# Dense 27-column packing of the transposed features, with each Gram PSUM buffer evacuated by a single engine through overlapping row blocks

A Trainium2 kernel in raw Bass, reviewed for correctness before it was run.

## The reference

~~~python
import numpy as np
import jax
import jax.numpy as jnp
def _softmax(x, axis=-1):
    return jax.nn.softmax(x, axis=axis)
def _gelu(x):
    return jax.nn.gelu(x, approximate=True)
def _silu(x):
    return jax.nn.silu(x)
def _sigmoid(x):
    return jax.nn.sigmoid(x)
def _layernorm(x, axis=-1, eps=1e-05):
    m = jnp.mean(x, axis=axis, keepdims=True)
    v = jnp.var(x, axis=axis, keepdims=True)
    return (x - m) / jnp.sqrt(v + eps)
def _scatter_add(tgt, idx, src, axis=0):
    return tgt.at[idx].add(src)
def _segment_sum(src, seg, n):
    return jax.ops.segment_sum(src, seg, n)
kernel_name = 'mk_rec_standalone_d1_rec_r8_b642ab'
def setup_inputs(seed: int=0):
    np.random.seed(seed)
    _w = jnp.asarray
    def _rec_inputs():
        import jax
        import jax.numpy as jnp
        _rk = jax.random.key(seed)
        r_embeddings = 8.78143e-05 + 1.00007 * jax.random.normal(jax.random.fold_in(_rk, 1), (2048, 27, 128), jnp.float32)
        return r_embeddings
    r_embeddings = _rec_inputs()
    def _L0_rec_setup():
        import jax, jax.numpy as jnp
        import numpy as np
        NUM_FEATURES = 27
        FEATURE_DIM = 128
        BATCH = 2048
        _TRIU_I, _TRIU_J = np.triu_indices(NUM_FEATURES, k=1)
        key = jax.random.key(seed)
        embeddings = jax.random.normal(key, (BATCH, NUM_FEATURES, FEATURE_DIM), dtype=jnp.float32)
        return {'embeddings': embeddings}
    _L0_rec_all = _L0_rec_setup()
    _L0_rec_in = {k: v for k, v in _L0_rec_all.items() if k in ()}
    del _L0_rec_all
    return {'r_embeddings': r_embeddings}
def reference(r_embeddings):
    import jax
    import jax.numpy as jnp
    def _L0_rec_ref(embeddings):
        import jax, jax.numpy as jnp
        import numpy as np
        NUM_FEATURES = 27
        FEATURE_DIM = 128
        BATCH = 2048
        _TRIU_I, _TRIU_J = np.triu_indices(NUM_FEATURES, k=1)
        B = embeddings.shape[0]
        interactions = jnp.einsum('bfd,bgd->bfg', embeddings, embeddings)
        flat_interactions = interactions[:, _TRIU_I, _TRIU_J]
        flat_embeddings = embeddings.reshape(B, -1)
        return jnp.concatenate([flat_embeddings, flat_interactions], axis=1)
    y = _L0_rec_ref(r_embeddings)
    return y
_drawn_inputs = setup_inputs
def setup_inputs(seed=0):
    import zlib
    import numpy as np
    out = dict(_drawn_inputs(seed))
    spreads = {}
    factors = {}
    for name, (base, spread) in spreads.items():
        noise = np.random.default_rng([zlib.crc32(name.encode()), seed]).standard_normal(out[name].shape)
        drawn = base * np.exp(spread * noise) if base else spread * noise
        out[name] = jnp.asarray(drawn.astype(out[name].dtype))
    for name, factor in factors.items():
        out[name] = (out[name] * factor).astype(out[name].dtype)
    return out
~~~

## The kernel before

This version passed the check below.

~~~python
from contextlib import ExitStack
import concourse.bass as bass
from concourse import mybir
F32 = mybir.dt.float32
ALU = mybir.AluOpType
P = 128
QUAD = 32
GROUP = P // QUAD
TILES_PER_SUPER = 4
BANK = 512
def build(nc, x, out):
    batches, feats, dim = x.shape
    assert dim == P and feats <= QUAD and batches % (P * TILES_PER_SUPER) == 0
    flat = feats * dim
    n_pairs = feats * (feats - 1) // 2
    firsts = feats - 1
    used = P - QUAD + firsts
    supers = batches // (P * TILES_PER_SUPER)
    assert supers >= 2
    groups = P // GROUP
    units = 4
    gram_unit = groups // units
    assert gram_unit * P == 2 * BANK
    tr_cut = [(feats * u + units - 1) // units for u in range(units + 1)]
    turn_cut = [(firsts * u + units - 1) // units for u in range(units + 1)]
    pair_at = [f * firsts - f * (f - 1) // 2 for f in range(feats)]
    fills = TILES_PER_SUPER * units + units
    with ExitStack() as ctx:
        def sb(name, shape):
            return ctx.enter_context(nc.sbuf_tensor(name, shape, F32))
        def sem(name):
            return ctx.enter_context(nc.semaphore(name))
        ident = sb("ident", [P, P])
        tile_x = [sb(f"tile_x{s}", [P, feats, dim]) for s in range(TILES_PER_SUPER)]
        xT = [sb(f"xT{s}", [P, P, QUAD]) for s in range(2)]
        gram = sb("gram", [P, TILES_PER_SUPER * groups, firsts])
        pairs = sb("pairs", [P, GROUP, n_pairs])
        tr_ps = [ctx.enter_context(nc.psum_tensor(f"tr_ps{s}", [P, 2, BANK // P, P], F32)) for s in range(2)]
        gram_ps = [ctx.enter_context(nc.psum_tensor(f"gram_ps{s}", [P, gram_unit, P], F32)) for s in range(2)]
        ident_zero = sem("ident_zero")
        consts_ready = sem("consts_ready")
        first_chunk = [sem(f"first_chunk{u}") for u in range(units)]
        x_loaded = [sem(f"x_loaded{s}") for s in range(TILES_PER_SUPER)]
        x_stored = [sem(f"x_stored{s}") for s in range(TILES_PER_SUPER)]
        tr_filled = sem("tr_filled")
        tr_copied = [sem(f"tr_copied{s}") for s in range(2)]
        gram_filled = sem("gram_filled")
        gram_copied = [sem(f"gram_copied{s}") for s in range(2)]
        pairs_stored = sem("pairs_stored")
        last_pairs_stored = sem("last_pairs_stored")
        pairs_free = sem("pairs_free")
        def rows(ap, tile):
            return ap[bass.ds(tile * P, P)]
        def halves(u):
            f0, f1 = tr_cut[u], tr_cut[u + 1]
            mid = f0 + (f1 - f0) // 2
            return (f0, mid), (mid, f1)
        def tr_fill(i, pos):
            return pos % 2, fills // 2 * i + pos // 2
        def turn_pos(final):
            return TILES_PER_SUPER * units if final else fills + 1
        def wait_pairs(eng, i, final):
            for u in (units - 2, units - 1):
                slot, uses = tr_fill(i, turn_pos(final) + u)
                eng.wait_ge(tr_copied[slot], 2 * (uses + 1))
        def pair_rows(i):
            dst = out[bass.ds(i * (P * TILES_PER_SUPER), P * TILES_PER_SUPER)]
            return dst.rearrange("(t b) n -> t b n", b=GROUP)[:, :, flat:flat + n_pairs]
        block = ctx.enter_context(nc.Block())
        @block.sync
        def _(sp):
            def load(tile, slot):
                sp.dma_start(tile_x[slot][:], rows(x, tile)).then_inc(x_loaded[slot], 16)
            def store(tile, slot):
                dst = rows(out, tile)[:, 0:flat].rearrange("p (f d) -> p f d", f=feats)
                sp.dma_start(dst, tile_x[slot][:]).then_inc(x_stored[slot], 16)
            for u in range(units):
                f0, f1 = tr_cut[u], tr_cut[u + 1]
                sp.dma_start(tile_x[0][:, f0:f1, :], x[0:P, f0:f1, :]).then_inc(first_chunk[u], 16)
            for s in range(1, TILES_PER_SUPER):
                load(s, s)
            for u in range(units):
                sp.wait_ge(first_chunk[u], 16)
            store(0, 0)
            with sp.Fori(0, supers - 1) as i:
                for m in range(1, TILES_PER_SUPER + 1):
                    slot, before = m % TILES_PER_SUPER, m - 1
                    sp.wait_ge(x_loaded[slot], 16 * i + 16)
                    store(4 * i + m, slot)
                    sp.wait_ge(tr_filled, fills * i + 4 * before + 4)
                    sp.wait_ge(x_stored[before], 16 * i + 16)
                    load(4 * i + m + 3, before)
            for m in range(1, TILES_PER_SUPER):
                sp.wait_ge(x_loaded[m], 16 * supers)
                store(4 * (supers - 1) + m, m)
            wait_pairs(sp, supers - 1, True)
            sp.dma_start(pair_rows(supers - 1), pairs[:]).then_inc(last_pairs_stored, 16)
            sp.wait_ge(last_pairs_stored, 16)
            for s in range(TILES_PER_SUPER):
                sp.wait_ge(x_stored[s], 16 * supers)
        @block.gpsimd
        def _(pool):
            nc.gpsimd.memset(ident[:], 0.0).then_inc(ident_zero, 1)
            pool.wait_ge(ident_zero, 1)
            nc.gpsimd.affine_select(out=ident[:], in_=ident[:], compare_op=ALU.not_equal, fill=1.0, base=0,
                                    pattern=[[-1, P]], channel_multiplier=1).then_inc(consts_ready, 1)
            for s in range(2):
                nc.gpsimd.memset(xT[s][:, :, feats:QUAD], 0.0).then_inc(consts_ready, 1)
            pool.sem_inc(pairs_free, 1)
            with pool.Fori(0, supers - 1) as i:
                wait_pairs(pool, i, False)
                pool.dma_start(pair_rows(i), pairs[:]).then_inc(pairs_stored, 16)
                pool.wait_ge(pairs_stored, 16 * i + 16)
                pool.sem_inc(pairs_free, 1)
        @block.tensor
        def _(pe):
            def transpose_unit(i, m, u):
                slot, uses = tr_fill(i, 4 * m + u)
                s = m % TILES_PER_SUPER
                pe.wait_ge(tr_copied[slot], 2 * uses)
                for half, (f0, f1) in enumerate(halves(u)):
                    for f in range(f0, f1):
                        last = nc.tensor.transpose(tr_ps[slot][:, half, f - f0, :], tile_x[s][:, f, :], ident[:])
                last.then_inc(tr_filled, 1)
            def gram_products(i, m, u):
                slot = u % 2
                pe.wait_ge(gram_copied[slot], 2 * (2 * (4 * i + m) + u // 2))
                src = xT[m % 2]
                for q in range(gram_unit):
                    b0 = (u * gram_unit + q) * GROUP
                    four = src[:, b0:b0 + GROUP, :]
                    last = nc.tensor.matmul(gram_ps[slot][0:used, q, 0:GROUP * firsts],
                                            four.rearrange("p b f -> p (b f)")[:, 1:1 + used],
                                            four[:, :, 0:firsts],
                                            start=True, stop=True)
                last.then_inc(gram_filled, 1)
            def wait_xT(i, m):
                for u in (units - 2, units - 1):
                    slot, uses = tr_fill(i, 4 * m + u)
                    pe.wait_ge(tr_copied[slot], 2 * (uses + 1))
            def turn_unit(i, u, final):
                slot, uses = tr_fill(i, turn_pos(final) + u)
                pe.wait_ge(tr_copied[slot], 2 * uses)
                for f in range(turn_cut[u], turn_cut[u + 1]):
                    n = f - turn_cut[u]
                    last = nc.tensor.transpose(tr_ps[slot][:, n // 4, n % 4, 0:used], gram[0:used, :, f],
                                               ident[0:used, 0:used])
                last.then_inc(tr_filled, 1)
            def supertile(i, final):
                for m in range(TILES_PER_SUPER):
                    for u in range(units):
                        if (m, u) >= (0, 2):
                            if u == 0:
                                wait_xT(i, m)
                            gram_products(i, m, u)
                        if (m, u) < (0, 1):
                            continue
                        ahead, v = m + 1 + (u + 1) // units, (u + 1) % units
                        if final and ahead >= TILES_PER_SUPER:
                            continue
                        if v == 0:
                            s = ahead % TILES_PER_SUPER
                            arrived = 16 * (ahead // TILES_PER_SUPER) + (0 if s == 0 else 16)
                            pe.wait_ge(x_loaded[s], 16 * i + arrived)
                        transpose_unit(i, ahead, v)
                if not final:
                    wait_xT(i, TILES_PER_SUPER)
                    gram_products(i, TILES_PER_SUPER, 0)
                for slot in range(2):
                    pe.wait_ge(gram_copied[slot], 2 * (2 * TILES_PER_SUPER * (i + 1)))
                for u in range(units):
                    turn_unit(i, u, final)
                if not final:
                    transpose_unit(i + 1, 1, 1)
                    gram_products(i, TILES_PER_SUPER, 1)
            pe.wait_ge(consts_ready, 3)
            for u in range(units):
                pe.wait_ge(first_chunk[u], 16)
                transpose_unit(0, 0, u)
            wait_xT(0, 0)
            gram_products(0, 0, 0)
            gram_products(0, 0, 1)
            pe.wait_ge(x_loaded[1], 16)
            transpose_unit(0, 1, 0)
            transpose_unit(0, 1, 1)
            with pe.Fori(0, supers - 1) as i:
                supertile(i, False)
            supertile(supers - 1, True)
        def copy_program(eng, copy, me):
            quads = (2 * me, 2 * me + 1)
            def copy_transposes(i, m, u):
                slot, _ = tr_fill(i, 4 * m + u)
                if u == 0 and not (isinstance(i, int) and 4 * i + m < 2):
                    eng.wait_ge(gram_filled, 16 * i + 4 * m - 4)
                eng.wait_ge(tr_filled, fills * i + 4 * m + u + 1)
                f0, f1 = halves(u)[me]
                copy(xT[m % 2][:, :, f0:f1],
                     tr_ps[slot][:, me, 0:f1 - f0, :].rearrange("p f b -> p b f")).then_inc(tr_copied[slot], 1)
            def copy_blocks(i, m, u):
                slot = u % 2
                eng.wait_ge(gram_filled, 16 * i + 4 * m + u + 1)
                t0 = (m % TILES_PER_SUPER) * groups + u * gram_unit
                for b in quads:
                    part = slice(b * QUAD, min(b * QUAD + QUAD, used))
                    last = copy(gram[part, t0:t0 + gram_unit, :],
                                gram_ps[slot][part, :, b * firsts:(b + 1) * firsts])
                last.then_inc(gram_copied[slot], 1)
            def copy_turns(i, u, final):
                slot, _ = tr_fill(i, turn_pos(final) + u)
                if u == 0:
                    eng.wait_ge(pairs_free, i + 1)
                eng.wait_ge(tr_filled, fills * i + turn_pos(final) + u + 1)
                mine = [f for f in range(turn_cut[u], turn_cut[u + 1]) if (f - turn_cut[u]) // 4 == me]
                for f in mine:
                    n = f - turn_cut[u]
                    src = tr_ps[slot][:, n // 4, n % 4, :].rearrange("p (b g) -> p b g", b=GROUP)
                    last = copy(pairs[:, :, pair_at[f]:pair_at[f] + firsts - f], src[:, :, f:firsts])
                last.then_inc(tr_copied[slot], 1)
            return copy_transposes, copy_blocks, copy_turns
        def run_copies(eng, copy, me):
            copy_transposes, copy_blocks, copy_turns = copy_program(eng, copy, me)
            def supertile(i, final):
                for m in range(TILES_PER_SUPER):
                    for u in range(units):
                        if (m, u) >= (0, 2):
                            copy_blocks(i, m, u)
                        if (m, u) < (0, 1):
                            continue
                        ahead, v = m + 1 + (u + 1) // units, (u + 1) % units
                        if final and ahead >= TILES_PER_SUPER:
                            continue
                        copy_transposes(i, ahead, v)
                for u in range(units):
                    copy_turns(i, u, final)
                if not final:
                    copy_blocks(i, TILES_PER_SUPER, 0)
                    copy_transposes(i + 1, 1, 1)
                    copy_blocks(i, TILES_PER_SUPER, 1)
            for u in range(units):
                copy_transposes(0, 0, u)
            copy_blocks(0, 0, 0)
            copy_blocks(0, 0, 1)
            copy_transposes(0, 1, 0)
            copy_transposes(0, 1, 1)
            with eng.Fori(0, supers - 1) as i:
                supertile(i, False)
            supertile(supers - 1, True)
        @block.vector
        def _(dve):
            run_copies(dve, nc.vector.tensor_copy, 0)
        @block.scalar
        def _(act):
            run_copies(act, nc.scalar.copy, 1)
def kernel(r_embeddings):
    import numpy as np
    import concourse.bacc as bacc
    from concourse.bass_utils import run_bass_kernel_spmd
    x = np.ascontiguousarray(r_embeddings)
    batches, feats, dim = x.shape
    width = feats * dim + feats * (feats - 1) // 2
    nc = bacc.Bacc("TRN2", target_bir_lowering=False, num_devices=1)
    x_dram = nc.dram_tensor("in_x_dram", x.shape, mybir.dt.from_np(x.dtype), kind="ExternalInput").ap()
    out_dram = nc.dram_tensor("out_dram", (batches, width), F32, kind="ExternalOutput").ap()
    build(nc, x_dram, out_dram)
    result = run_bass_kernel_spmd(nc, [{"in_x_dram": x}], core_ids=[0])
    return result.results[0]["out_dram"]
~~~

## The change

The change drops the padding of each sample to 32 feature columns, so `xT` holds 27 columns per sample and four samples form a dense 107 by 104 Gram product. Diagonal blocks now start at multiples of 27, which are not legal start partitions. Each copy therefore starts at partition 0 or 64, and blocks are written from the last to the first so that later copies replace the unwanted rows. VectorE evacuates Gram buffer 0 and ScalarE buffer 1, which halves the `gram_copied` counts.

~~~diff
--- before.py
+++ after.py
@@ -3,19 +3,19 @@
 from concourse import mybir
 F32 = mybir.dt.float32
 ALU = mybir.AluOpType
 P = 128
-QUAD = 32
-GROUP = P // QUAD
+GROUP = 4
 TILES_PER_SUPER = 4
 BANK = 512
 def build(nc, x, out):
     batches, feats, dim = x.shape
-    assert dim == P and feats <= QUAD and batches % (P * TILES_PER_SUPER) == 0
+    assert dim == P and GROUP * feats <= P and batches % (P * TILES_PER_SUPER) == 0
     flat = feats * dim
     n_pairs = feats * (feats - 1) // 2
     firsts = feats - 1
-    used = P - QUAD + firsts
+    cols = GROUP * firsts
+    used = GROUP * feats - 1
     supers = batches // (P * TILES_PER_SUPER)
     assert supers >= 2
     groups = P // GROUP
     units = 4
@@ -31,10 +31,10 @@
         def sem(name):
             return ctx.enter_context(nc.semaphore(name))
         ident = sb("ident", [P, P])
         tile_x = [sb(f"tile_x{s}", [P, feats, dim]) for s in range(TILES_PER_SUPER)]
-        xT = [sb(f"xT{s}", [P, P, QUAD]) for s in range(2)]
-        gram = sb("gram", [P, TILES_PER_SUPER * groups, firsts])
+        xT = [sb(f"xT{s}", [P, P, feats]) for s in range(2)]
+        gram = sb("gram", [used, TILES_PER_SUPER * groups, firsts])
         pairs = sb("pairs", [P, GROUP, n_pairs])
         tr_ps = [ctx.enter_context(nc.psum_tensor(f"tr_ps{s}", [P, 2, BANK // P, P], F32)) for s in range(2)]
         gram_ps = [ctx.enter_context(nc.psum_tensor(f"gram_ps{s}", [P, gram_unit, P], F32)) for s in range(2)]
         ident_zero = sem("ident_zero")
@@ -103,10 +103,8 @@
             nc.gpsimd.memset(ident[:], 0.0).then_inc(ident_zero, 1)
             pool.wait_ge(ident_zero, 1)
             nc.gpsimd.affine_select(out=ident[:], in_=ident[:], compare_op=ALU.not_equal, fill=1.0, base=0,
                                     pattern=[[-1, P]], channel_multiplier=1).then_inc(consts_ready, 1)
-            for s in range(2):
-                nc.gpsimd.memset(xT[s][:, :, feats:QUAD], 0.0).then_inc(consts_ready, 1)
             pool.sem_inc(pairs_free, 1)
             with pool.Fori(0, supers - 1) as i:
                 wait_pairs(pool, i, False)
                 pool.dma_start(pair_rows(i), pairs[:]).then_inc(pairs_stored, 16)
@@ -123,17 +121,16 @@
                         last = nc.tensor.transpose(tr_ps[slot][:, half, f - f0, :], tile_x[s][:, f, :], ident[:])
                 last.then_inc(tr_filled, 1)
             def gram_products(i, m, u):
                 slot = u % 2
-                pe.wait_ge(gram_copied[slot], 2 * (2 * (4 * i + m) + u // 2))
+                pe.wait_ge(gram_copied[slot], 2 * (4 * i + m) + u // 2)
                 src = xT[m % 2]
                 for q in range(gram_unit):
                     b0 = (u * gram_unit + q) * GROUP
                     four = src[:, b0:b0 + GROUP, :]
-                    last = nc.tensor.matmul(gram_ps[slot][0:used, q, 0:GROUP * firsts],
-                                            four.rearrange("p b f -> p (b f)")[:, 1:1 + used],
-                                            four[:, :, 0:firsts],
-                                            start=True, stop=True)
+                    rows_of_four = four.rearrange("p b f -> p (b f)")[:, 1:GROUP * feats]
+                    last = nc.tensor.matmul(gram_ps[slot][0:used, q, 0:cols], rows_of_four,
+                                            four[:, :, 0:firsts], start=True, stop=True)
                 last.then_inc(gram_filled, 1)
             def wait_xT(i, m):
                 for u in (units - 2, units - 1):
                     slot, uses = tr_fill(i, 4 * m + u)
@@ -166,15 +163,15 @@
                 if not final:
                     wait_xT(i, TILES_PER_SUPER)
                     gram_products(i, TILES_PER_SUPER, 0)
                 for slot in range(2):
-                    pe.wait_ge(gram_copied[slot], 2 * (2 * TILES_PER_SUPER * (i + 1)))
+                    pe.wait_ge(gram_copied[slot], 2 * TILES_PER_SUPER * (i + 1))
                 for u in range(units):
                     turn_unit(i, u, final)
                 if not final:
                     transpose_unit(i + 1, 1, 1)
                     gram_products(i, TILES_PER_SUPER, 1)
-            pe.wait_ge(consts_ready, 3)
+            pe.wait_ge(consts_ready, 1)
             for u in range(units):
                 pe.wait_ge(first_chunk[u], 16)
                 transpose_unit(0, 0, u)
             wait_xT(0, 0)
@@ -186,9 +183,10 @@
             with pe.Fori(0, supers - 1) as i:
                 supertile(i, False)
             supertile(supers - 1, True)
         def copy_program(eng, copy, me):
-            quads = (2 * me, 2 * me + 1)
+            block_rows = [(b, P // 2 if b * feats >= P // 2 else 0, b * feats + firsts)
+                          for b in reversed(range(GROUP))]
             def copy_transposes(i, m, u):
                 slot, _ = tr_fill(i, 4 * m + u)
                 if u == 0 and not (isinstance(i, int) and 4 * i + m < 2):
                     eng.wait_ge(gram_filled, 16 * i + 4 * m - 4)
@@ -197,14 +195,15 @@
                 copy(xT[m % 2][:, :, f0:f1],
                      tr_ps[slot][:, me, 0:f1 - f0, :].rearrange("p f b -> p b f")).then_inc(tr_copied[slot], 1)
             def copy_blocks(i, m, u):
                 slot = u % 2
+                if slot != me:
+                    return
                 eng.wait_ge(gram_filled, 16 * i + 4 * m + u + 1)
                 t0 = (m % TILES_PER_SUPER) * groups + u * gram_unit
-                for b in quads:
-                    part = slice(b * QUAD, min(b * QUAD + QUAD, used))
-                    last = copy(gram[part, t0:t0 + gram_unit, :],
-                                gram_ps[slot][part, :, b * firsts:(b + 1) * firsts])
+                for b, p0, p1 in block_rows:
+                    last = copy(gram[p0:p1, t0:t0 + gram_unit, :],
+                                gram_ps[slot][p0:p1, :, b * firsts:(b + 1) * firsts])
                 last.then_inc(gram_copied[slot], 1)
             def copy_turns(i, u, final):
                 slot, _ = tr_fill(i, turn_pos(final) + u)
                 if u == 0:
@@ -212,9 +211,9 @@
                 eng.wait_ge(tr_filled, fills * i + turn_pos(final) + u + 1)
                 mine = [f for f in range(turn_cut[u], turn_cut[u + 1]) if (f - turn_cut[u]) // 4 == me]
                 for f in mine:
                     n = f - turn_cut[u]
-                    src = tr_ps[slot][:, n // 4, n % 4, :].rearrange("p (b g) -> p b g", b=GROUP)
+                    src = tr_ps[slot][:, n // 4, n % 4, 0:GROUP * feats].rearrange("p (b g) -> p b g", b=GROUP)
                     last = copy(pairs[:, :, pair_at[f]:pair_at[f] + firsts - f], src[:, :, f:firsts])
                 last.then_inc(tr_copied[slot], 1)
             return copy_transposes, copy_blocks, copy_turns
         def run_copies(eng, copy, me):
~~~

## The check

The check is the build for the chip, then a run in the instruction-level simulator with its race detector on. The run must end, and the outputs must be finite and agree with the reference within bounds. The ways it can end:

A. it passes
B. a data race: two accesses to the same memory (SBUF, PSUM or DRAM) that nothing orders, a PSUM bank conflict among them
C. a semaphore race: a wait that different increments can meet, or an increment or clear that is not ordered with a wait and can change what the wait sees
D. deadlock or hang: instructions wait on each other for ever, whether the build finds the cycle, the simulator stops, or the run times out
E. NaN or inf turns up in an output or on the way
F. wrong values: finite, but they differ from the reference by more than the check allows
G. a read of memory that was never written or still holds another tile's data, or an access out of bounds
H. the build refuses the kernel: no space, an operand or instruction that the hardware rules do not allow, or a check of the builder such as low-precision accumulation
I. the chip stops the program with an error

## The review, before the run

The numbers are `feats` 27, `firsts` 26, `cols` 104, `used` 107, `supers` 4, `gram_unit` 8.

**Least trusted: overlapping writes in `copy_blocks`.** `block_rows` gives b=3 rows 64–106, b=2 rows 0–79, b=1 rows 0–52 and b=0 rows 0–25, in that order.
- The copies share the columns `t0:t0 + gram_unit`. Rows 64–79, 0–52 and 0–25 are therefore written more than once, with no wait between the copies.
- All four run on one engine, because `if slot != me: return` leaves slot 0 to VectorE and slot 1 to ScalarE. Both engines are strict FIFO.
- This is write-after-write only; no copy reads `gram`. The Trainium skill's page "VectorE: DVE Perf Modes" reports stale data for same-engine read-after-write, which is a different hazard.
- The passing version already trusted in-order completion: only `last` increments `gram_copied`, on behalf of an earlier copy.
- A race detector that demands a semaphore for every same-engine overlap would object here. That is the main risk.

**Final contents of `gram`.** Rows 0–25 hold block 0, 27–52 block 1, 54–79 block 2 and 81–106 block 3. Rows 26, 53 and 80 hold finite cross products. The stationary slice `[:, 1:GROUP * feats]` makes row b·27+f−1 mean feature f of sample b, so the blocks match.

**Turns.** `0:GROUP * feats` reshaped to 4×27 and sliced `f:firsts` reads at most column 81+25=106. The transpose writes 0–106, so column 107 is never read. Row offset g in f..25 means second feature f+1..26, which is the upper-triangle order.

**Uninitialised reads.** `tr_cut` is 0, 7, 14, 21, 27, so every `xT` column is written and no pad remains. The copies read `gram_ps` only inside 107×104 for all eight q, and the matmuls write all of that. The four copies cover all 107 rows of `gram`.

**Semaphore counts.**
- Each slot is used twice per tile and gets one increment per use. The wait `2 * (4 * i + m) + u // 2` equals the number of earlier uses.
- Before the turns, `2 * TILES_PER_SUPER * (i + 1)` is 8(i+1), exactly the copies of this supertile. The early `gram_products(i, 4, 0)` is copied after the turns and is not needed there.
- Each `gram_copied[slot]` now has one incrementing engine, so no mix of increments can meet its wait.
- `consts_ready` receives one increment, from `affine_select`, and PE waits for 1.

**Reuse of buffers.**
- `gram` is rewritten by `copy_blocks(i, 4, ·)` only after `copy_turns` has waited for all four turn fills on `tr_filled`. Both engines do this, even where they copy little.
- `xT` reuse still waits on `gram_filled` for 16i+4m−4, independently of the skipped blocks.
- The two engines write disjoint `t0` ranges of `gram`.
- The `tr_copied` and `pairs_free` protocols are unchanged.

**PSUM banks.** Each `gram_ps` slot is two whole banks. Slot 0 is read only by VectorE, slot 1 only by ScalarE, and PE refills a slot only after its count. `tr_ps` remains split by half, one bank per engine. The total is eight banks.

**Deadlock.** The engine programs lose waits and gain none, and PE waits for fewer increments. The wait graph is a subset of the old one.

**Build rules.** Start partitions are 0 or 64, and 64 carries only 43 rows. The 4×27 flattening is contiguous, fp32 offsets are 4-byte aligned, and the output is 104 columns. The padding constant `QUAD` has no remaining use. SBUF use falls.

**Numerics.** These are the same fp32 products, and the leftover rows are finite.

Chances: A 0.58, B 0.31, C 0.01, D 0.02, E 0.01, F 0.03, G 0.02, H 0.02, I 0.00.

Forecast: A

## The result

The version failed with a data race.

~~~text
RaceCondition: Single-core race (core 0)
WRITE(gram) without proper synchronization with prior op WRITE(gram) which is DVE instruction #5, but this WRITE is only synchronized with DVE instructions through #4.
Prior Instruction I-957 : DVE TensorCopy wait:S[gram_filled]>=1 out=[dt.float32@gram_set+212992:[[3328, 43], [1, 208]]] in=[dt.float32@gram_ps0_set+65614:[[1024, 43], [128, 8], [1, 26]]] 
Current Instruction I-958 : DVE TensorCopy out=[dt.float32@gram_set:[[3328, 80], [1, 208]]] in=[dt.float32@gram_ps0_set+52:[[1024, 80], [128, 8], [1, 26]]] 
~~~

## The repair

A later version passed the same check. Against the failing version:

~~~diff
--- before.py
+++ after.py
@@ -46,6 +46,7 @@
         tr_copied = [sem(f"tr_copied{s}") for s in range(2)]
         gram_filled = sem("gram_filled")
         gram_copied = [sem(f"gram_copied{s}") for s in range(2)]
+        block_copied = [sem(f"block_copied{n}") for n in range(2)]
         pairs_stored = sem("pairs_stored")
         last_pairs_stored = sem("last_pairs_stored")
         pairs_free = sem("pairs_free")
@@ -200,10 +201,13 @@
                     return
                 eng.wait_ge(gram_filled, 16 * i + 4 * m + u + 1)
                 t0 = (m % TILES_PER_SUPER) * groups + u * gram_unit
-                for b, p0, p1 in block_rows:
-                    last = copy(gram[p0:p1, t0:t0 + gram_unit, :],
-                                gram_ps[slot][p0:p1, :, b * firsts:(b + 1) * firsts])
-                last.then_inc(gram_copied[slot], 1)
+                before = (GROUP - 1) * (2 * (4 * i + m) + u // 2)
+                for n, (b, p0, p1) in enumerate(block_rows):
+                    if n:
+                        eng.wait_ge(block_copied[me], before + n)
+                    copy(gram[p0:p1, t0:t0 + gram_unit, :],
+                         gram_ps[slot][p0:p1, :, b * firsts:(b + 1) * firsts]
+                         ).then_inc(block_copied[me] if n < GROUP - 1 else gram_copied[slot], 1)
             def copy_turns(i, u, final):
                 slot, _ = tr_fill(i, turn_pos(final) + u)
                 if u == 0:
~~~

## Which parts matter

Each of these was run through the same check:

- only the part of the repair at lines 49 to 49 (from `pairs_stored = sem("pairs_stored")`) of the failing version: failed with a data race, as before

## Why

The fault is in `copy_blocks` of the failing version. It issues four copies from one engine into overlapping rows of `gram`, and nothing waits between them.

`block_rows` gives this order of row ranges (end exclusive), with `feats` 27 and `firsts` 26:
- b=3: rows 64 to 107
- b=2: rows 0 to 80
- b=1: rows 0 to 53
- b=0: rows 0 to 26

All four write the same columns, `t0:t0 + gram_unit`, and the result is right only if the later copy lands last. The loop attaches no increment to the first three copies and contains no wait. Only `last.then_inc(gram_copied[slot], 1)` follows it.

The message shows the first two copies of the first call.
- One row of `gram` is 4·32·26 = 3328 elements, and 212992 = 64·3328. I-957 therefore starts at row 64 and covers 43 rows: b=3, read from PSUM row 64, column 78.
- I-958 starts at row 0, covers 80 rows and reads column 52: b=2.
- Both cover 208 elements per row, so they collide in rows 64 to 79.
- The wait `gram_filled>=1` is that of `copy_blocks(0, 0, 0)`.

The instruction numbers fit. Before this call VectorE issues four `copy_transposes(0, 0, u)`, one copy each, which makes them #1 to #4 and the b=3 copy #5. PE issued `gram_products(0, 0, 0)` only after `wait_xT(0, 0)`, which waits for all the `tr_copied` increments of those four fills. The wait on `gram_filled` thus carries the completion of #1 to #4 back to VectorE. Nothing carries #5, so the tool says "only synchronized with DVE instructions through #4".

The version before the change had no such overlap. Each copy wrote the rows of its own 32-partition block, so two copies without a wait could not touch the same bytes.

The repair puts a semaphore into the chain. Copies 0, 1 and 2 of each call increment `block_copied[me]`, and copies 1, 2 and 3 first wait for `before + n`. Each call adds three increments and `before` is 3 times the number of earlier uses of this slot, so a use with k earlier ones waits for 3k+1, 3k+2 and 3k+3. Each value is reached only when the preceding copy has completed. One engine alone uses each semaphore, so increments cannot mix. The last copy increments `gram_copied[slot]` after the other three are known to be complete.

This cures the hazard: the overwriting order that the algorithm needs is now enforced. It does not merely hide the overlap.

The declaration of `block_copied` alone was run and fails with the same race, so the increments and waits in the loop do the work. They need the declaration for its name. No line of the repair is unrelated.

The report names only the first pair on VectorE. The pairs b=2 to b=1 and b=1 to b=0, and the same copies on ScalarE, have the same shape in the code, but no run reports them separately. Dropping any single wait was not run.

## On a chip

Nothing shown settles it. The Trainium skill's page "VectorE: DVE Perf Modes" measures stale data for unsynchronised same-engine read-after-write but gives no measurement for write-after-write; by its model of held instructions, which covers VectorE alone, the b=2 copy there would wait for the b=3 copy because the start quadrant changes, while the b=1 and b=0 copies each follow a copy that also starts in quadrant 0 and get no such hold. For the same copies on ScalarE the page gives no such model. If a later copy's write did land before an earlier one's, rows of a diagonal block could keep cross products between samples and the output could be wrong.

## The review in hindsight

The review named the right place as least trusted, and even the mechanism: "A race detector that demands a semaphore for every same-engine overlap would object here." It gave B 0.31 and still forecast A.

The step that went wrong is the conclusion drawn from "Both engines are strict FIFO" and "This is write-after-write only"; both statements are true in themselves. Issue order was taken as completion order, and write-after-write was set aside because the skill page measures only read-after-write. The check's race detector applied to these two overlapping writes, which nothing orders, so a missing measurement closes nothing.

The supporting argument, "The passing version already trusted in-order completion", did not transfer. In that version the copies before `last` wrote disjoint partitions, so it says nothing about two overlapping writes.

The code held a contrary sign, though a weak one, since `affine_select` also reads `ident` and the engine is GpSimd. GpSimd's `memset(ident[:], 0.0).then_inc(ident_zero, 1)` is followed by `pool.wait_ge(ident_zero, 1)` before `affine_select` touches `ident` again on the same engine. Looking for any same-engine overlap that the old kernel left without a semaphore would have tested the assumption.

The row ranges, the counts of `gram_copied` and, for the intended order of writes, the four blocks of `gram` were worked out correctly. Rows 26, 53 and 80 would hold products of the next sample's feature 0 with that same sample, not products across samples, but the turns never use them.

## What to carry to other kernels

When a change replaces disjoint writes by overlapping ones whose order decides the result, look for a wait or an explicit drain between each pair of writes, even if VectorE alone or ScalarE alone issues them all. Queue order on one engine alone did not order two overlapping writes for this race detector. The check accepted an increment on the last copy of a group as a signal to other engines for the whole group in the earlier kernel; such an increment does not order the group's members against each other. A passing kernel is no precedent for unordered overlapping writes if its own unordered writes were disjoint.
